# A change to a kernel

A Trainium2 kernel in raw Bass. Each change is traced through the code before it is run; then its result is given, and at the end why.

## The inputs

From the reference program:

~~~python
kernel_name = 'mk_perceiver_d4_seqx_r4_002b12'
~~~

The reference program's inputs, by name, type and shape:

~~~text
x: float32 [8, 64, 256]
ctx_1024: float32 [8, 1601, 256]
fside_SxS2_0: float32 [64, 1601]
mask_Bx1xSxS2_bk0: bool [8, 1, 64, 1601]
mask_BxS2_bk0: bool [8, 1601]
L0_xattn_W_pts: float32 [256, 16]
L0_xattn_b_pts: float32 [16]
L0_xattn_W_w: float32 [256, 16]
L0_xattn_b_w: float32 [16]
L0_xattn_W_k: float32 [256, 256]
L0_xattn_b_k: float32 [256]
L0_xattn_W_v: float32 [256, 256]
L0_xattn_b_v: float32 [256]
L0_xattn_W_o: float32 [256, 256]
L0_xattn_b_o: float32 [256]
L0_attn_w_qkv: float32 [768, 256]
L0_attn_b_qkv: float32 [768]
L0_attn_w_out: float32 [256, 256]
L0_attn_b_out: float32 [256]
L0_ffn_Wr: float32 [256, 8]
L0_ffn_br: float32 [8]
L0_ffn_W_up: float32 [4, 256, 682]
L0_ffn_b_up: float32 [4, 682]
L0_ffn_W_down: float32 [8, 682, 256]
L0_ffn_b_down: float32 [8, 256]
L1_xattn_W_q: float32 [256, 256]
L1_xattn_W_k: float32 [256, 256]
L1_xattn_W_v: float32 [256, 256]
L1_xattn_W_proj: float32 [256, 256]
L1_xattn_b_proj: float32 [256]
L1_attn_ln0_g: float32 [256]
L1_attn_ln0_b: float32 [256]
L1_attn_pre_g: float32 [256]
L1_attn_pre_b: float32 [256]
L1_attn_post_g: float32 [256]
L1_attn_post_b: float32 [256]
L1_attn_tm_decay: float32 [1024]
L1_attn_tm_first: float32 [1024]
L1_attn_tm_mix_k: float32 [256]
L1_attn_tm_mix_v: float32 [256]
L1_attn_tm_mix_r: float32 [256]
L1_attn_tm_Wk: float32 [256, 1024]
L1_attn_tm_Wv: float32 [256, 1024]
L1_attn_tm_Wr: float32 [256, 1024]
L1_attn_tm_Wo: float32 [1024, 256]
L1_attn_cm_mix_k: float32 [256]
L1_attn_cm_mix_r: float32 [256]
L1_attn_cm_Wk: float32 [256, 1024]
L1_attn_cm_Wv: float32 [1024, 256]
L1_attn_cm_Wr: float32 [256, 256]
L1_ffn_w_freq_real: float32 [256, 256]
L1_ffn_w_freq_imag: float32 [256, 256]
L1_ffn_bias: float32 [256]
L2_xattn_g1: float32 [256]
L2_xattn_b1: float32 [256]
L2_xattn_g2: float32 [256]
L2_xattn_b2: float32 [256]
L2_xattn_Wq: float32 [256, 1024]
L2_xattn_Wkv: float32 [256, 2048]
L2_xattn_Wout: float32 [1024, 256]
L2_attn_rkv_w: float32 [1536, 256]
L2_attn_out_w: float32 [256, 512]
L2_attn_time_decay: float32 [256]
L2_attn_time_first: float32 [256]
L2_attn_time_decay_rev: float32 [256]
L2_attn_time_first_rev: float32 [256]
L2_ffn_router_w: float32 [8, 256]
L2_ffn_expert_gate: float32 [8, 256, 512]
L2_ffn_expert_up: float32 [8, 256, 512]
L2_ffn_expert_down: float32 [8, 512, 256]
L2_ffn_shared_gate: float32 [256, 512]
L2_ffn_shared_up: float32 [256, 512]
L2_ffn_shared_down: float32 [512, 256]
L3_xattn_Wq: float32 [256, 256]
L3_xattn_bq: float32 [256]
L3_xattn_Wk: float32 [256, 256]
L3_xattn_Wv: float32 [256, 256]
L3_xattn_Wo: float32 [256, 256]
L3_xattn_bo: float32 [256]
L3_xattn_scale_mul_log: float32 [1, 16, 1, 1]
L3_attn_Wq: float32 [256, 1024]
L3_attn_Wk: float32 [256, 256]
L3_attn_Wv: float32 [256, 256]
L3_attn_Wo: float32 [1024, 256]
L3_ffn_gate_w: float32 [32, 256]
L3_ffn_gate_bias: float32 [32]
L3_ffn_w_gate: float32 [32, 128, 256]
L3_ffn_w_up: float32 [32, 128, 256]
L3_ffn_w_down: float32 [32, 256, 128]
L3_ffn_sh_gate: float32 [256, 256]
L3_ffn_sh_up: float32 [256, 256]
L3_ffn_sh_down: float32 [256, 256]
~~~

## The kernel

This version passes the check below. Parts that the changes do not touch are left out, as marked.

~~~python
from contextlib import ExitStack
import concourse.bass as bass
from concourse import mybir
F32 = mybir.dt.float32
F16 = mybir.dt.float16
I32 = mybir.dt.int32
U32 = mybir.dt.uint32
U8 = mybir.dt.uint8
BF16 = mybir.dt.bfloat16
ALU = mybir.AluOpType
ACT = mybir.ActivationFunctionType
AX = mybir.AxisListType
P = 128
B, S, D = 8, 64, 256
TOK = B * S
NT = TOK // P
# ... lines 17 to 23 left out
class Link:
    def __init__(self, sem):
        self.sem, self.n, self.loop = sem, 0, None
    def on(self, eng):
        self.eng = eng
        return self
# ... lines 30 to 34 left out
        self.loop, self.first = (i, per), self.n
# ... lines 36 to 39 left out
class Stages:
    def __init__(self, sem, names):
        self.sem, self.at = sem, {n: i + 1 for i, n in enumerate(names)}
    def wait(self, eng, name):
        eng.wait_ge(self.sem, self.at[name])
    def end(self, ins, name):
        assert name in self.at
        ins.then_inc(self.sem, 1)
class Core:
# ... lines 49 to 54 left out
        self.PS = ctx.enter_context(nc.psum_tensor("PS", [P, 8, BANK], F32))
# ... lines 56 to 63 left out
        self.pool_link = Link(self.sem("pool_link"))
    def sb(self, ctx, name, shape, dt=F32):
        return ctx.enter_context(self.nc.sbuf_tensor(name, shape, dt))
    def warm(self, bank, n):
        for _ in range(n):
            self.nc.tensor.matmul(self.PS[:, bank, :], self.hot[:, 0:P], self.hot[:], start=True, stop=True)
# ... lines 70 to 74 left out
    def sem(self, name):
        sem = self.nc.alloc_semaphore(name)
        self.sems.setdefault(name.split("_")[0], []).append(sem)
        return sem
# ... lines 79 to 88 left out
class Norm:
    def __init__(self, k, ctx, name, n=NT, runs=1):
        self.k, self.n, self.runs = k, n, runs
        self.first, self.roots, self.waits = k.norms, 0, 0
# ... lines 93 to 99 left out
    def root(self, act, scale=1.0, eps=0):
        k, link = self.k, self.k.act_link.on(act)
        self.roots += 1
        act.wait_ge(k.norm_spread, self.first + self.roots)
        link(k.nc.scalar.activation(self.rstd[:], self.mv[:, :, 1], ACT.Ln, bias=k.eps[:, eps:eps + 1], scale=scale))
        k.nc.scalar.activation(self.rstd[:], self.rstd[:], ACT.Exp, scale=-0.5).then_inc(k.norm_rooted, 1)
    def refine(self, link, scale=1.0, eps=LN_EPS):
        v = self.k.nc.vector
        self.waits += 1
        link.eng.wait_ge(self.k.norm_spread, self.first + self.waits)
        v.tensor_scalar(self.var[:], self.mv[:, :, 1], scale, eps, ALU.mult, ALU.add)
        link.eng.wait_ge(self.k.norm_rooted, self.first + self.waits)
# ... lines 112 to 114 left out
    def run(self, nc, link, dst, src, part=P, steps=("moments", "inverse", "scaling"), paced=None):
# ... lines 116 to 169 left out
    loaded = k.sem("latents_loaded")
# ... lines 171 to 201 left out
def layer_0_xattn(k):
    nc, PS, ins = k.nc, k.PS, k.ins
# ... lines 204 to 207 left out
    SCALE = 2.0 ** 6
    SLOTS = 3
    k.l0a_weights = SphereWeights(k)
    sem = lambda n: k.sem("l0x_" + n)
    st = Stages(sem("stage"), ["query", "query_psum", "query_t", "logits", "biased", "tanh", "picked", "weights_shift", "weights_exp",
# ... lines 213 to 220 left out
    with ExitStack() as c:
        sb = lambda n, shape, dt=F32: k.sb(c, "l0x_" + n, shape, dt)
# ... lines 223 to 238 left out
        first = sb("first", [P, NT])
# ... lines 240 to 264 left out
        with nc.Block() as block:
# ... lines 266 to 378 left out
            def _(act):
                act.preload_act_table_set("exp_and_others")
                act.wait_ge(kv_loaded, 32)
                nc.scalar.activation(w_kvh[:], w_kv[:], ACT.Copy, scale=SCALE).then_inc(kv_high, 1)
# ... lines 383 to 423 left out
            def _(dve):
# ... lines 425 to 431 left out
                v.scalar_tensor_tensor(w_kvl[:], w_kv[:], SCALE, w_kvh[:], ALU.mult, ALU.subtract).then_inc(kv_low, 1)
                st.wait(dve, "logits")
# ... lines 434 to 461 left out
                def low(n):
# ... lines 463 to 465 left out
                    v.tensor_tensor(flat(rl[:, n % 2, :, :, :]), PS[:, n % 2, :], flat(rh[:, n % 2, :, :, :]),
                                    ALU.subtract).then_inc(r_low, 1)
                def score(n):
# ... lines 469 to 475 left out
                def level(t):
# ... lines 477 to 482 left out
                    v.tensor_tensor(below[:], e, emax[:].unsqueeze(1).to_broadcast([P, NP, H]), ALU.subtract).then_inc(scored, 1)
# ... lines 484 to 488 left out
                def weigh(t, part):
                    dve.wait_ge(v_copied, (t + 1) * PAIRS)
                    at = slice(part * QUARTER, (part + 1) * QUARTER)
                    mine = heads(val[:, t % SLOTS, at, :])
# ... lines 493 to 508 left out
                def add(t):
                    dve.wait_ge(projected, t + 1)
                    if t == 0:
                        dve.wait_ge(x_biased, 1)
                    v.tensor_tensor(k.X[:, t, :], k.X[:, t, :], PS[:, Y_BANK, t % 2 * D:(t % 2 + 1) * D], ALU.add).then_inc(added, 1)
# ... lines 514 to 548 left out
class SphereWeights:
    SCALE = 2.0 ** 6
    def __init__(self, k):
        self.k, self.ctx = k, ExitStack()
        sb = lambda n, shape, dt=F32: k.sb(self.ctx, "l0a_" + n, shape, dt)
        self.w = sb("w_qkv", [P, NC, 3 * D])
        self.wh = sb("w_qkv_h", [P, NC, 3 * D], F16)
        self.wl = sb("w_qkv_l", [P, NC, 3 * D], F16)
# ... lines 557 to 559 left out
        self.loaded, self.rest_loaded = k.sem("l0a_w_loaded"), k.sem("l0a_rest_loaded")
# ... lines 561 to 568 left out
    def split_high(self, act):
        act.wait_ge(self.loaded, 16)
        self.k.nc.scalar.activation(self.wh[:], self.w[:], ACT.Copy, scale=self.SCALE).then_inc(self.high_made, 1)
    def split_low(self, dve):
        dve.wait_ge(self.high_made, 1)
        self.k.nc.vector.scalar_tensor_tensor(self.wl[:], self.w[:], self.SCALE, self.wh[:], ALU.mult,
                                              ALU.subtract).then_inc(self.split_made, 1)
def layer_0_attn(k):
    nc, PS, w = k.nc, k.PS, k.l0a_weights
    DH = D // H
    R = H // 2
    HB = B // 2
# ... lines 581 to 583 left out
    TOP = GAIN * GAIN
# ... lines 585 to 587 left out
    sem = lambda n: k.sem("l0a_" + n)
    paced = sem("paced")
    normed, turned, x_high, x_low = sem("normed"), sem("turned"), sem("x_high"), sem("x_low")
    qk_made, qk_biased, squared, scaled = sem("qk_made"), sem("qk_biased"), sem("squared"), sem("scaled")
# ... lines 592 to 594 left out
    logs, ratio, angle, distance, score = sem("logs"), sem("ratio"), sem("angle"), sem("distance"), sem("score")
# ... lines 596 to 598 left out
    with ExitStack() as c:
        sb = lambda n, shape, dt=F32: k.sb(c, "l0a_" + n, shape, dt)
        pair = lambda n, shape, dt=F32: [sb(f"{n}{h}", shape, dt) for h in range(2)]
        xn = sb("xn", [P, NT, D])
        xh = sb("xh", [P, NC, TOK], F16)
        xl = sb("xl", [P, NC, TOK], F16)
# ... lines 605 to 627 left out
        mine = lambda t, h: t[:, h * HB:(h + 1) * HB, :].rearrange("p b n -> p (b n)")
# ... lines 629 to 632 left out
        with nc.Block() as block:
# ... lines 634 to 648 left out
            def _(pe):
# ... lines 650 to 665 left out
                for t in range(NT):
                    pe.wait_ge(x_low, t // HT + 1)
                    project(PS[:, t, :], t, slice(0, 2 * D)).then_inc(qk_made, 1)
# ... lines 669 to 686 left out
                def scores(b):
# ... lines 688 to 699 left out
                pe.wait_ge(scaled, 1)
                k.warm(SPARE, 12)
                pe.wait_ge(blank, 1)
                for h in range(2):
                    pe.wait_ge(stacked_high, h + 1)
                    pe.wait_ge(stacked_low, h + 1)
                    if h == 0:
# ... lines 707 to 714 left out
                        scores(1).then_inc(scored, 1)
# ... lines 716 to 718 left out
                        scores(3).then_inc(scored, 1)
                    else:
# ... lines 721 to 724 left out
                        scores(5).then_inc(scored, 1)
                        scores(6)
                        scores(7).then_inc(scored, 1)
# ... lines 728 to 733 left out
                pe.wait_ge(score, 1)
# ... lines 735 to 772 left out
            def _(act):
# ... lines 774 to 784 left out
                def high(h):
                    act.wait_ge(scaled, h + 1)
# ... lines 787 to 801 left out
                def both_logs(h):
                    act.wait_ge(clipped, h + 1)
                    nc.scalar.activation(mine(g, h), mine(a, h), ACT.Ln, bias=one[:], scale=-1.0 / TOP).then_inc(logs, 1)
                    act.wait_ge(logs, 2 * h + 1)
                    nc.scalar.activation(mine(a, h), mine(a, h), ACT.Ln, bias=one[:], scale=1.0 / TOP).then_inc(logs, 1)
# ... lines 807 to 822 left out
                for h in range(2):
                    nc.scalar.activation(mine(g, h), mine(g, h), ACT.Arctan).then_inc(angle, 1)
                act.preload_act_table_set("natural_log_exp_and_others")
                for h in range(2):
                    act.wait_ge(distance, h + 1)
                    link(nc.scalar.activation(mine(g, h), mine(g, h), ACT.Ln, bias=far[:], scale=4.0))
                    for p0, p1 in UNITS:
                        if 2 * p0 // HB == h:
                            nc.scalar.activation(few(a, p0, p1), few(g, p0, p1), ACT.Exp, scale=-3.2).then_inc(score, 1)
# ... lines 832 to 837 left out
            def _(dve):
# ... lines 839 to 843 left out
                for h in range(2):
                    at = slice(h * HT * P, (h + 1) * HT * P)
                    dve.wait_ge(x_high, h + 1)
                    v.tensor_tensor(xl[:, :, at], PS[:, 6 + h, :].rearrange("p (c n) -> p c n", c=NC), xh[:, :, at],
                                    ALU.subtract).then_inc(x_low, 1)
# ... lines 849 to 862 left out
                def scale(h):
                    v.tensor_tensor(heads(qn[h]), heads(qk[h]), rn[:, h, :].unsqueeze(2).to_broadcast([P, 2 * HT * H, DH]),
                                    ALU.mult).then_inc(scaled, 1)
# ... lines 866 to 911 left out
                for h in range(2):
                    dve.wait_ge(logs, 2 * h + 2)
                    v.tensor_tensor(mine(g, h), mine(g, h), mine(a, h), ALU.subtract).then_inc(ratio, 1)
# ... lines 915 to 930 left out
                for u, (p0, p1) in enumerate(UNITS):
                    dve.wait_ge(score, u + 1)
# ... lines 933 to 962 left out
def layer_0_ffn(k):
    nc, PS, ins = k.nc, k.PS, k.ins
    E, F, G = 8, 682, 4
    TOP = TOK // E
# ... lines 967 to 972 left out
    st = Stages(k.sem("l0f_stage"), ["xn", "xn_psum", "xn_t", "logits", "shifted", "exped", "prob", "prob_psum",
                                     "rank_t", "rank_psum", "rank"])
    loaded = k.sem("l0f_loaded")
    up_loaded = [k.sem(f"l0f_up_loaded{g}") for g in range(G)]
    down_loaded = [k.sem(f"l0f_down_loaded{g}") for g in range(G)]
# ... lines 978 to 984 left out
    with ExitStack() as c:
        sb = lambda n, shape, dt=F32: k.sb(c, f"l0f_{n}", shape, dt)
# ... lines 987 to 992 left out
        xn = sb("xn", [P, NT, D])
        xnT = sb("xnT", [P, NC, TOK])
# ... lines 995 to 1002 left out
        order = sb("order", [P, TOP])
# ... lines 1004 to 1011 left out
        with nc.Block() as block:
# ... lines 1013 to 1035 left out
            def _(pe):
# ... lines 1037 to 1040 left out
                st.wait(pe, "xn_t")
# ... lines 1042 to 1110 left out
                pe.wait_ge(turned_read, G)
# ... lines 1112 to 1122 left out
            def _(act):
                act.preload_act_table_set("natural_log_exp_and_others")
                norm.root(act)
                st.wait(act, "xn_psum")
# ... lines 1127 to 1152 left out
            def _(dve):
# ... lines 1154 to 1156 left out
                st.wait(dve, "logits")
                logits = PS[:, 2, 0:NT * E].rearrange("p (t e) -> p t e", e=E)
# ... lines 1159 to 1180 left out
                for t in range(NT):
                    v.tensor_tensor(pick[:, t, :, :], order[:].unsqueeze(1).to_broadcast([P, E, TOP]),
                                    rank[:, t, :].unsqueeze(2).to_broadcast([P, E, TOP]), ALU.is_equal).then_inc(picks, 1)
# ... lines 1184 to 1201 left out
        sb = lambda n, shape, dt=F32: k.sb(self.ctx, "l2x_" + n, shape, dt)
# ... lines 1203 to 1207 left out
        self.loaded = [k.sem(f"l2x_ctx_loaded{s}") for s in range(2)]
# ... lines 1209 to 1213 left out
        to, of, sem = self.rows[:, b % 2, :, :], self.k.ins["ctx_1024"][b], self.loaded[b % 2]
# ... lines 1215 to 1239 left out
        at = lambda t: self.rows[:, b % 2, t, :]
# ... lines 1241 to 1251 left out
def layer_1_ffn(k):
    nc, PS, ins = k.nc, k.PS, k.ins
    st = Stages(k.sem("l1f_stage"), ["xn", "xn_psum", "xn_t", "left", "left_copied", "both", "both_copied",
                                     "projected", "added"])
    loaded = k.sem("l1f_loaded")
    paced = k.sem("l1f_paced")
    with ExitStack() as c:
# ... lines 1259 to 1264 left out
        xn = k.sb(c, "l1f_xn", [P, NT, D])
        xnT = k.sb(c, "l1f_xnT", [P, NC, TOK])
# ... lines 1267 to 1269 left out
        with nc.Block() as block:
# ... lines 1271 to 1277 left out
            def _(pe):
# ... lines 1279 to 1283 left out
                st.wait(pe, "xn_t")
# ... lines 1285 to 1301 left out
                st.end(project_tokens(k, two_banks(k, 6), [xnT[:, j, :] for j in range(NC)],
                                      [m[:, j, :] for j in range(NC)], bias[:]), "projected")
            @block.scalar
            def _(act):
                act.preload_act_table_set("natural_log_exp_and_others")
                norm.root(act)
                st.wait(act, "xn_psum")
                st.end(nc.scalar.activation(xnT[:], PS[:, 0:2, :], ACT.Copy), "xn_t")
# ... lines 1310 to 1315 left out
            def _(dve):
                link = k.dve_link.on(dve)
# ... lines 1318 to 1324 left out
class ExpertUnits:
    RING, SPLIT = 4, 4
    SCALE = 2.0 ** 8
    def __init__(self, k, c, name, weights, routed, per):
        self.k, self.weights = k, weights
        total, width = weights.shape[0], weights.shape[2]
        self.order = list(range(routed, total)) + list(range(routed))
        self.total, self.shared = total, total - routed
        self.group = [0 if v < self.shared else 1 + (v - self.shared) // per for v in range(total)]
        self.first = [v == 0 or self.group[v] != self.group[v - 1] for v in range(total)]
        self.last = [v == total - 1 or self.group[v] != self.group[v + 1] for v in range(total)]
        self.loaded = [k.sem(f"{name}_unit_loaded{q}") for q in range(self.RING)]
        self.w_high, self.w_low = k.sem(name + "_w_high"), k.sem(name + "_w_low")
        self.gate_made, self.up_made, self.down_made = (k.sem(f"{name}_{s}") for s in ("gate_made", "up_made", "down_made"))
        self.silu_made, self.hidden_made = k.sem(name + "_silu_made"), k.sem(name + "_hidden_made")
        self.h_high, self.h_low, self.summed = (k.sem(f"{name}_{s}") for s in ("h_high", "h_low", "summed"))
        sb = lambda n, shape, dt=F32: k.sb(c, f"{name}_{n}", shape, dt)
# ... lines 1342 to 1348 stand in the diff
        self.hl = [sb(f"hidden_l{q}", [P, TOK], F16) for q in range(2)]
    def load_weights(self, sp):
        for v in range(self.total):
            if v >= self.RING:
                sp.wait_ge(self.w_low, v - self.RING + 1)
            sp.dma_start(self.w[v % self.RING][:], self.weights[self.order[v]]).then_inc(self.loaded[v % self.RING], 16)
    def split_high(self, act, v):
# ... lines 1356 to 1373 stand in the diff
        if v >= 2:
            pe.wait_ge(self.hidden_made, v - 1)
        for part, made in ((0, self.gate_made), (1, self.up_made)):
            terms = [(w, x, j) for w, x in ((self.wh, xh), (self.wh, xl), (self.wl, xh)) for j in range(NC)]
            for i, (w, x, j) in enumerate(terms):
                at = (part * NC + j) * P
                last = self.k.nc.tensor.matmul(PS[:, 2 * q + part, :], w[s][:, at:at + P], x[:, j, :], start=(i == 0),
                                               stop=(i == len(terms) - 1))
            last.then_inc(made, 1)
    def down(self, pe, v):
        q, s, g = v % 2, v % self.SPLIT, self.group[v]
        pe.wait_ge(self.h_low, v + 1)
        if self.first[v] and g >= 2:
            pe.wait_ge(self.summed, g - 1)
        for t in range(NT):
            out = two_banks(self.k, 4 + 2 * (g % 2))[t]
            at = slice(t * P, (t + 1) * P)
            for i, (h, w) in enumerate(((self.hh, self.wh), (self.hh, self.wl), (self.hl, self.wh))):
                last = self.k.nc.tensor.matmul(out, h[q][:, at], w[s][:, 2 * NC * P:], start=(self.first[v] and t % 2 == 0 and i == 0),
                                               stop=(self.last[v] and i == 2), skip_group_check=True)
        last.then_inc(self.down_made, 1)
    def gate(self, act, v):
        q = v % 2
        act.wait_ge(self.gate_made, v + 1)
        if v >= 2:
            act.wait_ge(self.hidden_made, v - 1)
        self.k.nc.scalar.activation(self.silu[q][:], self.k.PS[:, 2 * q, :], ACT.Silu,
                                    scale=1.0 / self.SCALE).then_inc(self.silu_made, 1)
    def hidden_high(self, act, v):
        q = v % 2
        act.wait_ge(self.hidden_made, v + 1)
        if v >= 2:
            act.wait_ge(self.down_made, v - 1)
        self.k.nc.scalar.activation(self.hh[q][:], self.hidden[q][:], ACT.Copy).then_inc(self.h_high, 1)
    def hide(self, dve, v):
        q = v % 2
        dve.wait_ge(self.silu_made, v + 1)
        dve.wait_ge(self.up_made, v + 1)
        if v >= 2:
            dve.wait_ge(self.h_high, v - 1)
        self.k.nc.vector.tensor_tensor(self.hidden[q][:], self.silu[q][:], self.k.PS[:, 2 * q + 1, :],
                                       ALU.mult).then_inc(self.hidden_made, 1)
    def hidden_low(self, dve, v):
        q = v % 2
        dve.wait_ge(self.h_high, v + 1)
        if v >= 2:
            dve.wait_ge(self.down_made, v - 1)
        self.k.nc.vector.tensor_tensor(self.hl[q][:], self.hidden[q][:], self.hh[q][:], ALU.subtract).then_inc(self.h_low, 1)
    def add(self, dve, v, gates):
        if not self.last[v]:
            return
        k, g = self.k, self.group[v]
        bank = 4 + 2 * (g % 2)
        dve.wait_ge(self.down_made, v + 1)
        if g > 0:
            dve.wait_ge(self.summed, g)
        if g == 0:
            flat = k.X[:].rearrange("p t d -> p (t d)")
            last = k.nc.vector.scalar_tensor_tensor(flat, k.PS[:, bank:bank + 2, :].rearrange("p b n -> p (b n)"),
                                                    self.SCALE ** -2, flat, ALU.mult, ALU.add)
        else:
            for t in range(NT):
                last = k.nc.vector.scalar_tensor_tensor(k.X[:, t, :], two_banks(k, bank)[t], gates[:, t, g - 1:g], k.X[:, t, :],
                                                        ALU.mult, ALU.add)
        last.then_inc(self.summed, 1)
def layer_2_ffn(k):
# ... lines 1440 to 1448 stand in the diff
        xn = k.sb(c, "l2f_xn", [P, NT, D])
        xnT = k.sb(c, "l2f_xnT", [P, NC, TOK])
        xh, xl, xsh, xsl = (k.sb(c, "l2f_" + n, [P, NC, TOK], F16) for n in ("xh", "xl", "xsh", "xsl"))
        logits = k.sb(c, "l2f_logits", [P, NT, E])
        best = k.sb(c, "l2f_best", [P, NT, 8])
        where = k.sb(c, "l2f_where", [P, NT, 8], U32)
        where_f = k.sb(c, "l2f_where_f", [P, NT])
        score = k.sb(c, "l2f_score", [P, NT])
        order_i = k.sb(c, "l2f_order_i", [P, E], I32)
        order = k.sb(c, "l2f_order", [P, E])
        gates = k.sb(c, "l2f_gates", [P, NT, E])
        act_tick = k.sb(c, "l2f_act_tick", [1, 1])
        norm = Norm(k, c, "l2f_norm")
        units = ExpertUnits(k, c, "l2f", ins["L2_ffn_units"], E * PER, PER)
        N, SH = units.total, units.shared
        with nc.Block() as block:
# ... lines 1465 to 1469 left out
            def _(pool):
                link = k.pool_link.on(pool)
                link(nc.gpsimd.iota(order_i[:], [[1, E]], base=0, channel_multiplier=0))
                link(nc.gpsimd.tensor_copy(order[:], order_i[:]))
                units.split_low(pool, 0, 2)
                st.wait(pool, "top")
                st.end(nc.gpsimd.tensor_copy(where_f[:], where[:, :, 0]), "score")
                units.split_low(pool, 2, N)
            @block.tensor
            def _(pe):
# ... lines 1480 to 1491 stand in the diff
                units.down(pe, 0)
                st.wait(pe, "scaled")
                for b in range(NC):
                    for t in range(NT):
                        last = nc.tensor.transpose(PS[:, 6 + b, t * P:(t + 1) * P], xn[:, t, b * P:(b + 1) * P], k.ident[:])
                st.end(last, "scaled_psum")
                for v in range(2, N):
                    if v == SH:
                        st.wait(pe, "scaled_low")
                    units.up(pe, v, xh if v < SH else xsh, xl if v < SH else xsl)
                    units.down(pe, v - 1)
                units.down(pe, N - 1)
            @block.scalar
            def _(act):
# ... lines 1506 to 1525 stand in the diff
                for v in range(2, N + 1):
                    units.hidden_high(act, v - 1)
                    if v < N:
                        units.gate(act, v)
                    if v + 2 < N:
                        units.split_high(act, v + 2)
            @block.vector
            def _(dve):
                link = k.dve_link.on(dve)
# ... lines 1535 to 1541 stand in the diff
                    last = v_.max(best[:, t, :], logits[:, t, :])
                link(last)
                for t in range(NT):
                    last = v_.max_index(where[:, t, :], best[:, t, :], logits[:, t, :])
                st.end(last, "top")
# ... lines 1547 to 1568 stand in the diff
        w_r = k.sb(c, "l3f_w_r", [P, NC, E])
        b_r = k.sb(c, "l3f_b_r", [P, E])
        xn = k.sb(c, "l3f_xn", [P, NT, D])
        xnT = k.sb(c, "l3f_xnT", [P, NC, TOK])
        xh, xl = (k.sb(c, "l3f_" + n, [P, NC, TOK], F16) for n in ("xh", "xl"))
        scores = k.sb(c, "l3f_scores", [P, NT, E])
        sc = k.sb(c, "l3f_sc", [P, NT, G, PER])
        hi = k.sb(c, "l3f_hi", [P, NT, G, 2])
        lo = k.sb(c, "l3f_lo", [P, NT, G, 2])
        group = k.sb(c, "l3f_group", [P, NT, G])
        other = k.sb(c, "l3f_other", [P, NT, G])
        before = k.sb(c, "l3f_before", [P, G, G])
        beats = k.sb(c, "l3f_beats", [P, NT, G, G])
        ties = k.sb(c, "l3f_ties", [P, NT, G, G])
        kept = k.sb(c, "l3f_kept", [P, NT, G])
# ... lines 1584 to 1586 left out
        gates = k.sb(c, "l3f_gates", [P, NT, E])
        TAKEN = -1e30
        norm = Norm(k, c, "l3f_norm")
        units = ExpertUnits(k, c, "l3f", ins["L3_ffn_units"], E, 1)
        N = units.total
        with nc.Block() as block:
# ... lines 1593 to 1597 left out
            @block.gpsimd
            def _(pool):
                link = k.pool_link.on(pool)
                link(nc.gpsimd.memset(before[:], 1.0))
                nc.gpsimd.affine_select(out=before[:], in_=before[:], compare_op=ALU.is_ge, fill=0.0, base=-1,
                                        pattern=[[1, G], [-1, G]], channel_multiplier=0).then_inc(before_made, 1)
                units.split_low(pool, 0, N)
            @block.tensor
            def _(pe):
# ... lines 1607 to 1623 stand in the diff
            def _(act):
# ... lines 1625 to 1634 stand in the diff
                units.gate(act, 0)
                units.split_high(act, 2)
                for v in range(1, N + 1):
                    units.hidden_high(act, v - 1)
                    if v < N:
                        units.gate(act, v)
                    if v + 2 < N:
                        units.split_high(act, v + 2)
            @block.vector
            def _(dve):
                link = k.dve_link.on(dve)
# ... lines 1646 to 1654 stand in the diff
                flat = sc[:].rearrange("p t g n -> p t (g n)")
                link(v.tensor_tensor(flat, scores[:], b_r[:].unsqueeze(1).to_broadcast([P, NT, E]), ALU.add))
                v.tensor_tensor(hi[:], sc[:, :, :, 0:2], sc[:, :, :, 2:4], ALU.max)
# ... lines 1658 to 1672 stand in the diff
                                     ALU.mult))
# ... lines 1674 to 1681 stand in the diff
                                     ALU.mult))
                for t in range(NT):
                    last = v.max(best[:, t, :], flat[:, t, :])
                link(last)
# ... lines 1686 to 1691 stand in the diff
                link(v.reciprocal(wsum[:], wsum[:]))
# ... lines 1693 to 1699 stand in the diff
                    units.add(dve, u - 2, gates)
                units.add(dve, N - 1, gates)
def layer_1_attn(k):
    nc, PS, ins = k.nc, k.PS, k.ins
    HU = 4 * D
    J = HU // P
    CLAMP, EPS = 60.0, 1e-8
    sem = lambda n: k.sem("l1a_" + n)
    decays = Stages(sem("decay_stage"), ["starts", "rate", "decay", "fades"])
# ... lines 1709 to 1719 left out
    with ExitStack() as c:
# ... lines 1721 to 1724 left out
        first = k.sb(c, "l1a_first", [P, J])
# ... lines 1726 to 1730 left out
        xnT = k.sb(c, "l1a_xnT", [P, NC, TOK])
# ... lines 1732 to 1764 left out
        with nc.Block() as block:
# ... lines 1766 to 1865 left out
            def _(act):
# ... lines 1867 to 1890 left out
                for j in range(J):
# ... lines 1892 to 1903 left out
                    nc.scalar.activation(rwkv[:, j, :], kv[:, j % 2, :], ACT.Copy, scale=first[:, j:j + 1]).then_inc(num_begun, 1)
# ... lines 1905 to 1987 left out
def layer_2_attn(k):
    nc, PS, ins = k.nc, k.PS, k.ins
    HIGH = 1e38
    GROUPS = 2 * NC
    st = Stages(k.sem("l2a_stage"), ["xn_psum", "added"])
    rates_loaded, w_loaded, w_o_loaded = (k.sem(f"l2a_{s}_loaded") for s in ("rates", "w", "w_o"))
    filled, paced, scaled, turned_act, turned_dve = (k.sem(f"l2a_{s}") for s in ("filled", "paced", "scaled",
# ... lines 1995 to 2001 left out
    R, K, V = range(3)
    with ExitStack() as c:
        sb = lambda name, shape, dt=F32: k.sb(c, "l2a_" + name, shape, dt)
# ... lines 2005 to 2011 left out
        xn = sb("xn", [P, NT, D])
        xnT = sb("xnT", [P, NC, TOK])
        fresh = sb("fresh", [P, TOK])
        step = sb("step", [P, GROUPS, TOK])
        gate = sb("gate", [P, GROUPS, TOK])
        key = sb("key", [P, 2, TOK])
        val = sb("val", [P, 2, TOK])
        top = sb("top", [P, 1 + TOK])
# ... lines 2020 to 2031 left out
        with nc.Block() as block:
# ... lines 2033 to 2051 left out
            def _(pe):
                k.warm_through_norm(pe, paced, WARM_BANK)
                for t in range(NT):
                    pe.wait_ge(scaled, t + 1)
# ... lines 2056 to 2102 left out
            def _(act):
# ... lines 2104 to 2108 left out
                st.wait(act, "xn_psum")
                nc.scalar.activation(xnT[:, 0, :], PS[:, 0, :], ACT.Copy).then_inc(turned_act, 1)
# ... lines 2111 to 2173 left out
            def _(dve):
# ... lines 2175 to 2177 left out
                for t in range(NT):
                    last = v.tensor_scalar(xn[:, t, :], k.X[:, t, :], norm.mv[:, t, 0:1], norm.rstd[:, t:t + 1],
                                           ALU.subtract, ALU.mult)
                    last.then_inc(scaled, 1)
# ... lines 2182 to 2188 left out
                st.wait(dve, "xn_psum")
                v.tensor_copy(xnT[:, 1, :], PS[:, 1, :]).then_inc(turned_dve, 1)
# ... lines 2191 to 2193 left out
                def compare(g):
# ... lines 2195 to 2201 left out
                    v.tensor_tensor(above[:, g % 2, :], top[:, 0:TOK], key[:, g % 2, :],
                                    ALU.subtract).then_inc(compared, 1)
# ... lines 2204 to 2246 left out
class GroupedWeights:
    SCALE = 2.0 ** 8
    WIDTH = H * 64 + 2 * 4 * 64
    def __init__(self, k):
# ... lines 2251 to 2254 left out
        mine = lambda a: a[:].rearrange("p c n -> p (c n)")[:, 0:NC * self.WIDTH]
        self.flat = [mine(a) for a in (self.ctx32, self.ctxh, self.ctxl)]
        self.w, self.wh, self.wl = (a.rearrange("p (c n) -> p c n", c=NC) for a in self.flat)
        self.loaded, self.split_made = k.sem("l3a_w_loaded"), k.sem("l3a_w_split")
# ... lines 2259 to 2262 left out
    def split(self, pool):
        nc, link = self.k.nc, self.k.pool_link.on(pool)
        w, wh, wl = self.flat
# ... lines 2266 to 2268 left out
        nc.gpsimd.tensor_tensor(wl, w, wh, ALU.subtract).then_inc(self.split_made, 1)
def layer_3_attn(k):
    nc, PS, ins, w = k.nc, k.PS, k.ins, k.l3a_weights
# ... lines 2272 to 2274 left out
    HB = B // 2
# ... lines 2276 to 2279 left out
    sem = lambda n: k.sem("l3a_" + n)
# ... lines 2281 to 2288 left out
    with ExitStack() as c:
        sb = lambda n, shape, dt=F32: k.sb(c, "l3a_" + n, shape, dt)
# ... lines 2291 to 2294 left out
        xn = sb("xn", [P, NT, D])
        xh = sb("xh", [P, NC, TOK], F16)
        xl = sb("xl", [P, NC, TOK], F16)
# ... lines 2298 to 2313 left out
        with nc.Block() as block:
# ... lines 2315 to 2319 left out
            def _(pool):
# ... lines 2321 to 2331 left out
                nc.gpsimd.tensor_tensor(w_vl[:], w_v[:], w_vh[:], ALU.subtract).then_inc(v_split, 1)
                nc.gpsimd.memset(v_pair[:], 0.0).then_inc(blank, 1)
            @block.tensor
            def _(pe):
# ... lines 2336 to 2365 left out
                def scores(b):
# ... lines 2367 to 2377 left out
                    for r in range(R):
                        for n, (x, y) in enumerate(((qh, kh), (qh, kl), (ql, kh))):
                            for i in range(2):
                                mine = slice(i * S, (i + 1) * S)
# ... lines 2382 to 2409 left out
                for g in range(KVH):
                    features(PS[:, g, :], H * DH + g * P, slice(0, TOK), lows=2 if g == 0 else None).then_inc(k_made, 1)
# ... lines 2412 to 2439 left out
            def _(act):
# ... lines 2441 to 2447 left out
                def query(h, pair):
                    act.wait_ge(q_made, HB * h + pair + 1)
                    nc.scalar.activation(qh[h][:, 2 * pair:2 * pair + 2, :].rearrange("p r n -> p (r n)"),
                                         PS[:, (4 + pair, pair % 2)[h], :], ACT.Copy,
                                         scale=Q_GAIN * DH ** -0.5 / w.SCALE).then_inc(q_high, 1)
# ... lines 2453 to 2463 left out
                for g in range(KVH):
                    act.wait_ge(k_made, g + 1)
                    nc.scalar.activation(kh[:, g, :], PS[:, g, :], ACT.Copy, scale=K_GAIN / w.SCALE).then_inc(k_high, 1)
# ... lines 2467 to 2489 left out
            def _(dve):
# ... lines 2491 to 2493 left out
                for h in range(2):
                    at = slice(h * HT * P, (h + 1) * HT * P)
                    dve.wait_ge(x_high, h + 1)
                    v.tensor_tensor(xl[:, :, at], PS[:, 6 + h, :].rearrange("p (c n) -> p c n", c=NC), xh[:, :, at],
                                    ALU.subtract).then_inc(x_low, 1)
                def query(h, pair):
                    dve.wait_ge(q_high, HB * h + pair + 1)
                    flat = lambda a: a[h][:, 2 * pair:2 * pair + 2, :].rearrange("p r n -> p (r n)")
                    v.scalar_tensor_tensor(flat(ql), PS[:, (4 + pair, pair % 2)[h], :], Q_GAIN * DH ** -0.5 / w.SCALE, flat(qh),
                                           ALU.mult, ALU.subtract).then_inc(q_low, 1)
                def shift(b):
# ... lines 2505 to 2507 left out
                    v.tensor_tensor(rows(p[:, b, :]), got, rmax[:, b, :].unsqueeze(2).to_broadcast([P, R, S]),
                                    ALU.subtract).then_inc(shifted, 1)
# ... lines 2510 to 2516 left out
                for g in range(KVH):
                    dve.wait_ge(k_high, g + 1)
                    v.scalar_tensor_tensor(kl[:, g, :], PS[:, g, :], K_GAIN / w.SCALE, kh[:, g, :], ALU.mult,
                                           ALU.subtract).then_inc(k_low, 1)
# ... lines 2521 to 2553 left out
def context_attention(k, name, normed, finished, later=None):
    nc, PS, ins = k.nc, k.PS, k.ins
    DH = D // H
    R = H // 2
    F = 2 * DH
# ... lines 2559 to 2570 left out
    STEPS = KT * G2
# ... lines 2572 to 2582 left out
    R_, E, O_, P_ = ("R", 0, 0), ("E", 0, 0), ("O", 0, 0), ("P", 0, 0)
    if normed:
# ... lines 2585 to 2589 left out
        first = [("Q", 0, 0), ("K", 0, 0), ("K", 0, 1), ("N", 0, 0), ("N", 0, 1), ("I", 0, 0), ("Z", 0, 0), ("I", 0, 1), ("U", 0, 0),
# ... lines 2591 to 2593 left out
    else:
# ... lines 2595 to 2597 left out
        first = [("Q", 0, 0), ("K", 0, 0), ("K", 0, 1), ("K", 1, 0), ("K", 1, 1), ("Y", 0, 0), ("V", 0, 0), ("V", 1, 0),
# ... lines 2599 to 2609 left out
    order = prepared + [it for b in range(B) for s in range(STEPS) for it in at_step(b, s)] + tail
# ... lines 2611 to 2615 left out
    st = Stages(k.sem(name + "_stage"), ["xn", "xn_psum", "xn_t", "q", "q_free", "q_three"])
    loaded = {n: k.sem(f"{name}_loaded_{n}") for n in ("k", "q", "v", "rest")}
# ... lines 2618 to 2633 left out
    if normed:
        q_scales = Stages(k.sem(name + "_q_scale_stage"), ["ln_in", "ln", "exp_in", "exp"])
# ... lines 2636 to 2639 left out
    with ExitStack() as c_:
        sb = lambda n, shape, dt=F32: k.sb(c_, f"{name}_{n}", shape, dt)
        w = sb("w", [P, 4, NC, D])
        wh = sb("wh", [P, 2, NC, D], F16)
        wl = sb("wl", [P, 2, NC, D], F16)
        b_o = sb("b_o", [P, D])
        xn = sb("xn", [P, NT, D])
        xnT = sb("xnT", [P, NC, TOK])
# ... lines 2648 to 2707 left out
        with nc.Block() as block:
# ... lines 2709 to 2765 left out
            def _(pool):
# ... lines 2767 to 2774 left out
                def split_weights(j, of):
# ... lines 2776 to 2778 left out
                    nc.gpsimd.tensor_tensor(wl[:, j, :, :], w[:, 1 + j, :, :], wh[:, j, :, :], ALU.subtract).then_inc(w_parts, 1)
# ... lines 2780 to 2799 left out
                def split_keys(b):
                    if b == 0:
                        pool.wait_ge(const_rows, 16)
                    for c in range(NC):
                        for h, (at, n) in enumerate(halves):
# ... lines 2805 to 2811 left out
                            nc.gpsimd.tensor_tensor(kl[:, c, at:at + n], k32[:, at:at + n], kh[:, c, at:at + n],
                                                    ALU.subtract).then_inc(key_low, 1)
# ... lines 2814 to 2821 left out
                for b in range(1, B):
# ... lines 2823 to 2826 left out
                    nc.gpsimd.tensor_tensor(ctxl[:], ctx32[:], ctxh[:], ALU.subtract).then_inc(ctx_parts, 1)
# ... lines 2828 to 2836 left out
            def _(pe):
# ... lines 2838 to 2841 left out
                def item(it):
# ... lines 2843 to 2845 left out
                    if kind == "Q":
                        st.wait(pe, "xn_t")
# ... lines 2848 to 3271 left out
def layer_2_xattn(k):
    nc, PS, ins = k.nc, k.PS, k.ins
# ... lines 3274 to 3276 left out
    U = B * R
# ... lines 3278 to 3310 left out
    st = Stages(k.sem("l2x_stage"), ["lat", "lat_psum", "lat_first", "lat_rest", "added"])
    paced, tokens_high, tokens_low = k.sem("l2x_paced"), k.sem("l2x_tokens_high"), k.sem("l2x_tokens_low")
    loaded = {n: k.sem(f"l2x_loaded_{n}") for n in ("q", "k", "rest")}
# ... lines 3314 to 3325 left out
    with ExitStack() as c_:
        sb = lambda n, shape, dt=F32: k.sb(c_, f"l2x_{n}", shape, dt)
# ... lines 3328 to 3365 left out
        with nc.Block() as block:
# ... lines 3367 to 3424 left out
            def _(pool):
# ... lines 3426 to 3436 left out
                def split_high(b, j):
                    n, p, of, high, _ = part_of(b, j)
                    pool.wait_ge(rows_made, NP_ * b + j + 1)
                    for at in pieces(b, n):
                        i = at.stop - at.start
                        last = nc.gpsimd.tensor_tensor(high[:, at], of[:, at],
                                                       one[0:p, at].unsqueeze(2).unsqueeze(3).to_broadcast([p, i, NC, P]), ALU.mult)
                    last.then_inc(rows_high, 1)
# ... lines 3445 to 3461 left out
            def _(pe):
# ... lines 3463 to 3486 left out
                def scores(u):
# ... lines 3488 to 3671 left out
            def _(dve):
# ... lines 3673 to 3690 left out
                def score(u):
# ... lines 3692 to 3860 left out
def build(nc, ins, out, which=None):
# ... lines 3862 to 3879 left out
~~~

## The check

Each version is built for the chip and then run in the instruction-level simulator with its race detector on. The run must end, and the outputs must be finite and agree with the reference within bounds. A version can fail by a data race, a semaphore race, a deadlock, NaN or inf, wrong values, a read of memory that it has not written, or a refusal by the build. The simulator fills memory that was never written with NaN and refuses most reads of bytes that still belong to an earlier tile.

## Change 1, to the kernel above

~~~diff
--- before.py
+++ after.py
@@ -1342,7 +1342,6 @@
         self.w = [sb(f"unit{q}", [P, width]) for q in range(self.RING)]
         self.wh = [sb(f"unit_h{q}", [P, width], F16) for q in range(self.SPLIT)]
         self.wl = [sb(f"unit_l{q}", [P, width], F16) for q in range(self.SPLIT)]
-        self.scale = sb("scale", [P, 1])
         self.silu = [sb(f"silu{q}", [P, TOK]) for q in range(2)]
         self.hidden = [sb(f"hidden{q}", [P, TOK]) for q in range(2)]
         self.hh = [sb(f"hidden_h{q}", [P, TOK], F16) for q in range(2)]
@@ -1356,18 +1355,16 @@
         act.wait_ge(self.loaded[v % self.RING], 16 * (v // self.RING + 1))
         if v >= self.SPLIT:
             act.wait_ge(self.down_made, v - self.SPLIT + 1)
-        self.k.nc.scalar.activation(self.wh[v % self.SPLIT][:], self.w[v % self.RING][:], ACT.Copy,
-                                    scale=self.SCALE).then_inc(self.w_high, 1)
+        w, wh = self.w[v % self.RING][:], self.wh[v % self.SPLIT][:]
+        self.k.nc.scalar.activation(wh, w, ACT.Copy, scale=self.SCALE)
+        self.k.nc.scalar.activation(w, w, ACT.Copy, scale=self.SCALE).then_inc(self.w_high, 1)
     def split_low(self, pool, first, end):
-        link = self.k.pool_link.on(pool)
-        if first == 0:
-            link(self.k.nc.gpsimd.memset(self.scale[:], self.SCALE))
         for v in range(first, end):
-            w = self.w[v % self.RING][:]
+            w, wh, wl = self.w[v % self.RING], self.wh[v % self.SPLIT], self.wl[v % self.SPLIT]
             pool.wait_ge(self.w_high, v + 1)
-            link(self.k.nc.gpsimd.tensor_tensor(w, w, self.scale[:].to_broadcast(list(w.shape)), ALU.mult))
-            self.k.nc.gpsimd.tensor_tensor(self.wl[v % self.SPLIT][:], w, self.wh[v % self.SPLIT][:],
-                                           ALU.subtract).then_inc(self.w_low, 1)
+            for at in (slice(0, 3 * P), slice(3 * P, 6 * P)):
+                last = self.k.nc.gpsimd.tensor_tensor(wl[:, at], w[:, at], wh[:, at], ALU.subtract)
+            last.then_inc(self.w_low, 1)
     def up(self, pe, v, xh, xl):
         PS, q, s = self.k.PS, v % 2, v % self.SPLIT
         pe.wait_ge(self.w_low, v + 1)
@@ -1440,9 +1437,10 @@
     nc, PS, ins = k.nc, k.PS, k.ins
     E, FF = 8, 512
     PER = FF // P
-    st = Stages(k.sem("l2f_stage"), ["xn", "xn_psum", "xn_t", "xn_low", "logits", "top", "score", "scaled", "scaled_psum",
+    st = Stages(k.sem("l2f_stage"), ["xn", "xn_psum", "xn_f32", "xn_t", "logits", "top", "score", "scaled", "scaled_psum",
                                      "scaled_t", "scaled_low"])
-    loaded = k.sem("l2f_loaded")
+    loaded, xn_low = k.sem("l2f_loaded"), k.sem("l2f_xn_low")
+    gates_made = k.sem("l2f_gates_made")
     paced = k.sem("l2f_paced")
     with ExitStack() as c:
         w_r = k.sb(c, "l2f_w_r", [P, NC, E])
@@ -1480,12 +1478,13 @@
                 k.warm_through_norm(pe, paced, 7)
                 st.wait(pe, "xn")
                 st.end(to_feature_major(k, xn, 0), "xn_psum")
-                k.warm(7, 6)
-                st.wait(pe, "xn_low")
+                k.warm(7, 4)
+                st.wait(pe, "xn_f32")
                 pe.wait_ge(loaded, 16)
                 st.end(project_tokens(k, [PS[:, 6, t * E:(t + 1) * E] for t in range(NT)],
                                       [xnT[:, j, :] for j in range(NC)], [w_r[:, j, :] for j in range(NC)]),
                        "logits")
+                pe.wait_ge(xn_low, 1)
                 units.up(pe, 0, xh, xl)
                 units.up(pe, 1, xh, xl)
                 k.warm(7, 5)
@@ -1506,20 +1505,21 @@
                 act.preload_act_table_set("natural_log_exp_and_others")
                 norm.root(act)
                 units.split_high(act, 0)
+                st.wait(act, "xn_psum")
+                st.end(nc.scalar.activation(xnT[:], PS[:, 0:2, :], ACT.Copy), "xn_f32")
+                st.wait(act, "xn_f32")
+                st.end(nc.scalar.activation(xh[:], PS[:, 0:2, :], ACT.Copy), "xn_t")
                 units.split_high(act, 1)
-                st.wait(act, "xn_psum")
-                nc.scalar.activation(xnT[:], PS[:, 0:2, :], ACT.Copy)
-                st.end(nc.scalar.activation(xh[:], PS[:, 0:2, :], ACT.Copy), "xn_t")
                 st.wait(act, "score")
                 link = k.act_link.on(act)
                 link(nc.scalar.activation(score[:], best[:, :, 0], ACT.Sigmoid))
+                units.split_high(act, 2)
+                units.gate(act, 0)
+                units.hidden_high(act, 0)
+                units.gate(act, 1)
                 for t in range(NT):
                     last = nc.scalar.activation(xn[:, t, :], xn[:, t, :], ACT.Copy, scale=score[:, t:t + 1])
                 st.end(last, "scaled")
-                units.gate(act, 0)
-                units.split_high(act, 2)
-                units.hidden_high(act, 0)
-                units.gate(act, 1)
                 units.split_high(act, 3)
                 st.wait(act, "scaled_psum")
                 st.end(nc.scalar.activation(xsh[:], PS[:, 6:8, :], ACT.Copy), "scaled_t")
@@ -1535,7 +1535,7 @@
                 v_ = nc.vector
                 st.end(norm.run(nc, link, xn, k.X, paced=paced), "xn")
                 st.wait(dve, "xn_t")
-                st.end(v_.tensor_tensor(xl[:], PS[:, 0:2, :], xh[:], ALU.subtract), "xn_low")
+                v_.tensor_tensor(xl[:], PS[:, 0:2, :], xh[:], ALU.subtract).then_inc(xn_low, 1)
                 st.wait(dve, "logits")
                 link(v_.tensor_copy(logits[:].rearrange("p t e -> p (t e)"), PS[:, 6, 0:NT * E]))
                 for t in range(NT):
@@ -1547,22 +1547,28 @@
                 units.hide(dve, 0)
                 units.hidden_low(dve, 0)
                 units.hide(dve, 1)
-                st.wait(dve, "score")
-                for t in range(NT):
-                    v_.tensor_scalar(gates[:, t, :], order[:], where_f[:, t:t + 1], units.SCALE ** -2, ALU.is_equal, ALU.mult)
-                st.wait(dve, "scaled_t")
-                st.end(v_.tensor_tensor(xsl[:], PS[:, 6:8, :], xsh[:], ALU.subtract), "scaled_low")
                 for v in range(2, N + 1):
                     units.hidden_low(dve, v - 1)
+                    if v == 3:
+                        st.wait(dve, "scaled_t")
+                        st.end(v_.tensor_tensor(xsl[:], PS[:, 6:8, :], xsh[:], ALU.subtract), "scaled_low")
                     if v < N:
                         units.hide(dve, v)
+                    if v == 2:
+                        st.wait(dve, "score")
+                        v_.tensor_tensor(gates[:], order[:].unsqueeze(1).to_broadcast([P, NT, E]),
+                                         where_f[:].unsqueeze(2).to_broadcast([P, NT, E]), ALU.is_equal).then_inc(gates_made, 1)
+                        dve.wait_ge(gates_made, 1)
+                        v_.tensor_scalar(gates[:], gates[:], units.SCALE ** -2, None, ALU.mult).then_inc(gates_made, 1)
+                        dve.wait_ge(gates_made, 2)
                     units.add(dve, v - 2, gates)
                 units.add(dve, N - 1, gates)
 def layer_3_ffn(k):
     nc, PS, ins = k.nc, k.PS, k.ins
     E, G, TOP_G, SCALE = 32, 8, 4, 2.5
     PER = E // G
-    st = Stages(k.sem("l3f_stage"), ["xn", "xn_psum", "xn_t", "xn_low", "logits", "scores"])
+    st = Stages(k.sem("l3f_stage"), ["xn", "xn_psum", "xn_f32", "xn_t", "logits", "scores"])
+    xn_low = k.sem("l3f_xn_low")
     loaded, before_made = k.sem("l3f_loaded"), k.sem("l3f_before_made")
     paced = k.sem("l3f_paced")
     with ExitStack() as c:
@@ -1607,17 +1613,16 @@
                 k.warm_through_norm(pe, paced, 7)
                 st.wait(pe, "xn")
                 st.end(to_feature_major(k, xn, 0), "xn_psum")
-                k.warm(7, 6)
-                st.wait(pe, "xn_low")
+                k.warm(7, 4)
+                st.wait(pe, "xn_f32")
                 pe.wait_ge(loaded, 16 * 2)
                 st.end(project_tokens(k, [PS[:, 6, t * E:(t + 1) * E] for t in range(NT)],
                                       [xnT[:, j, :] for j in range(NC)], [w_r[:, j, :] for j in range(NC)]),
                        "logits")
+                pe.wait_ge(xn_low, 1)
                 units.up(pe, 0, xh, xl)
                 for v in range(1, N):
                     units.up(pe, v, xh, xl)
-                    if v == 1:
-                        k.warm(7, 8)
                     units.down(pe, v - 1)
                 units.down(pe, N - 1)
             @block.scalar
@@ -1625,10 +1630,11 @@
                 act.preload_act_table_set("natural_log_exp_and_others")
                 norm.root(act)
                 units.split_high(act, 0)
+                st.wait(act, "xn_psum")
+                st.end(nc.scalar.activation(xnT[:], PS[:, 0:2, :], ACT.Copy), "xn_f32")
+                st.wait(act, "xn_f32")
+                st.end(nc.scalar.activation(xh[:], PS[:, 0:2, :], ACT.Copy), "xn_t")
                 units.split_high(act, 1)
-                st.wait(act, "xn_psum")
-                nc.scalar.activation(xnT[:], PS[:, 0:2, :], ACT.Copy)
-                st.end(nc.scalar.activation(xh[:], PS[:, 0:2, :], ACT.Copy), "xn_t")
                 st.wait(act, "logits")
                 st.end(nc.scalar.activation(scores[:].rearrange("p t e -> p (t e)"), PS[:, 6, 0:NT * E],
                                             ACT.Sigmoid), "scores")
@@ -1646,9 +1652,10 @@
                 v = nc.vector
                 st.end(norm.run(nc, link, xn, k.X, paced=paced), "xn")
                 st.wait(dve, "xn_t")
-                st.end(v.tensor_tensor(xl[:], PS[:, 0:2, :], xh[:], ALU.subtract), "xn_low")
+                v.tensor_tensor(xl[:], PS[:, 0:2, :], xh[:], ALU.subtract).then_inc(xn_low, 1)
                 units.hide(dve, 0)
                 units.hidden_low(dve, 0)
+                units.hide(dve, 1)
                 st.wait(dve, "scores")
                 dve.wait_ge(loaded, 16 * 2)
                 dve.wait_ge(before_made, 1)
@@ -1658,15 +1665,15 @@
                 link(v.tensor_tensor(lo[:], sc[:, :, :, 0:2], sc[:, :, :, 2:4], ALU.min))
                 v.tensor_tensor(group[:], hi[:, :, :, 0], hi[:, :, :, 1], ALU.max)
                 v.tensor_tensor(other[:], hi[:, :, :, 0], hi[:, :, :, 1], ALU.min)
+                units.hidden_low(dve, 1)
                 link(v.tensor_tensor(kept[:], lo[:, :, :, 0], lo[:, :, :, 1], ALU.max))
                 link(v.tensor_tensor(other[:], other[:], kept[:], ALU.max))
                 link(v.tensor_tensor(group[:], group[:], other[:], ALU.add))
-                for t in range(NT):
-                    mine = group[:, t, :].unsqueeze(2).to_broadcast([P, G, G])
-                    theirs = group[:, t, :].unsqueeze(1).to_broadcast([P, G, G])
-                    v.tensor_tensor(beats[:, t, :, :], theirs, mine, ALU.is_gt)
-                    last = v.tensor_tensor(ties[:, t, :, :], theirs, mine, ALU.is_equal)
-                link(last)
+                mine = group[:].unsqueeze(3).to_broadcast([P, NT, G, G])
+                theirs = group[:].unsqueeze(2).to_broadcast([P, NT, G, G])
+                v.tensor_tensor(beats[:], theirs, mine, ALU.is_gt)
+                link(v.tensor_tensor(ties[:], theirs, mine, ALU.is_equal))
+                units.hide(dve, 2)
                 link(v.tensor_tensor(ties[:].rearrange("p t g n -> p t (g n)"),
                                      ties[:].rearrange("p t g n -> p t (g n)"),
                                      before[:].rearrange("p g n -> p (g n)").unsqueeze(1).to_broadcast([P, NT, G * G]),
@@ -1674,8 +1681,7 @@
                 link(v.tensor_tensor(beats[:], beats[:], ties[:], ALU.add))
                 link(v.tensor_reduce(kept[:], beats[:], AX.X, ALU.add))
                 link(v.tensor_scalar(kept[:], kept[:], float(TOP_G), None, ALU.is_lt))
-                units.hide(dve, 1)
-                units.hidden_low(dve, 1)
+                units.hidden_low(dve, 2)
                 in_group = "p t g n -> p (t g) n"
                 link(v.tensor_tensor(sc[:].rearrange(in_group), sc[:].rearrange(in_group),
                                      kept[:].rearrange("p t g -> p (t g)").unsqueeze(2).to_broadcast([P, NT * G, PER]),
@@ -1686,6 +1692,8 @@
                 for t in range(NT):
                     last = v.match_replace(left[:, t, :], best[:, t, :], flat[:, t, :], TAKEN)
                 link(last)
+                units.add(dve, 0, gates)
+                units.hide(dve, 3)
                 link(v.scalar_tensor_tensor(scores[:], left[:], TAKEN, scores[:], ALU.is_equal, ALU.mult))
                 link(v.tensor_reduce(wsum[:], scores[:], AX.X, ALU.add))
                 link(v.tensor_scalar(wsum[:], wsum[:], 1e-20, None, ALU.add))
@@ -1693,7 +1701,9 @@
                 link(v.tensor_scalar(wsum[:], wsum[:], SCALE * units.SCALE ** -2, None, ALU.mult))
                 link(v.tensor_tensor(gates[:], scores[:],
                                      wsum[:].unsqueeze(2).to_broadcast([P, NT, E]), ALU.mult))
-                for u in range(2, N + 1):
+                units.hidden_low(dve, 3)
+                units.add(dve, 1, gates)
+                for u in range(4, N + 1):
                     if u < N:
                         units.hide(dve, u)
                         units.hidden_low(dve, u)
~~~

### Trace

1. Hunks in order.
- `ExpertUnits`: `self.scale` is dropped, along with the pool memset and multiply.
- `split_high`: ACT writes `wh`, then `w` in place, with `w_high` on the second.
- `split_low`: two pool subtracts over columns 0:384 and 384:768, with `w_low` on the last.
- l2f stages: `xn_low` leaves the chain and `xn_f32` enters before `xn_t`. New semaphores are `xn_low` and `gates_made`.
- l2f PE: 4 warms, a wait on `xn_f32`, the logits into bank 6, then `xn_low` before `up`.
- l2f ACT: `xnT` ends `xn_f32`, `xh` ends `xn_t`. `split_high(1)`, `split_high(2)`, the gates and the `xn` scaling move.
- l2f DVE: `xl` increments `xn_low`. The `xsl` split moves to v==3 and the gates to v==2, in two operations.
- l3f: the same stage change. The warm at v==1 is dropped. `hide`/`hidden_low` 1 to 3 and `add` 0 and 1 are spread through routing, `beats`/`ties` become one 4-D operation each, and the loop starts at 4.

2. `split_high`. Does the in-place scaling clobber `w` before `wh` is made? Both run on ACT, with no wait between them. The first reads each element that the second later overwrites, a write-after-read, and the second reads `w`, not `wh`, so no read-after-write arises. `w_high` sits on the later one. Pool waits `w_high >= v+1` before reading both tensors. At v=4, SP waits `w_low >= 1` before reloading slot 0, which follows pool's read and, through `w_high`, both ACT operations. The reload is closed by `sp.wait_ge(self.w_low, v - self.RING + 1)`.

3. `split_low` coverage. `up` takes columns up to (1*2+1)*128+128 = 512, and `down` takes `2 * NC * P:` = 512 onward as the moving operand for a 256-column output, so the width is 768 = 6P. The two slices cover it exactly. Each Q7 core works on its own partitions in both pieces, and neither reads the other's output. Pool's reuse of `wl` slot 0 at v=4 is held by `w_high >= 5`, behind ACT's `down_made >= 1`. Removing `scale` removes its only reader too.

4. The l2f stage semaphore. Its values are now xn 1, xn_psum 2, xn_f32 3, xn_t 4, logits 5, top 6, score 7. `Stages.end` only does `ins.then_inc(self.sem, 1)`, and `wait` compares with the name's number. A name is therefore sound only if no increment listed after it can arrive before one that its number counts. DVE ends 1 and PE ends 2 after waiting on 1. ACT waits 2 and ends 3. Who may add the fourth?

5. ACT after 3: `st.wait(act, "xn_f32")`, then the `xh` activation with `"xn_t"`. PE after 3: `st.wait(pe, "xn_f32")`, `pe.wait_ge(loaded, 16)`, the projection, and the end of `"logits"`. The projection reads `xnT` and `w_r` and writes bank 6. Nothing printed makes PE wait for `xh`: its `pe.wait_ge(xn_low, 1)` comes after the logits end. ACT and PE both pass at value 3 and are then independent.

6. If the projection finishes first, PE moves the semaphore from 3 to 4. DVE stands at `st.wait(dve, "xn_t")`, that is `>= 4`, and is released while ACT may still be writing `xh`. It then subtracts `xh[:]` into `xl`. In the usual order ACT supplies the 4 and PE the 5. The same wait can thus be met by two different, unordered increments. The body of `project_tokens` is left out, but its call receives no stage and no `xh`, so the printed lines give no order.

7. Did the old chain have this? PE waited `xn_low`, which DVE ended after `xn_t`, so logits always came after both. The changed wait removes exactly that edge. The new ACT self-wait orders ACT's own two increments only and leaves PE alone.

8. l3f repeats it: xn_f32 3, xn_t 4, logits 5. ACT ends `xn_t` after `xh`, PE ends `logits` after `xn_f32` and `loaded >= 32`, and DVE waits `xn_t`. The fourth increment is again open. ACT's own wait for `logits` at 5 needs both, so that one is safe.

9. PSUM around this place. The `xh` read of banks 0 and 1 overlaps logits in bank 6 and warms in bank 7, which are different banks. `up(0)` writes banks 0 and 1 after `xn_low`, so DVE's read is done. In the intended order no collision appears.

10. l2f progress. ACT runs `gate(0)`, `hidden_high(0)`, `gate(1)`, then the scaling. DVE runs `hide(0)`, `hidden_low(0)`, `hide(1)`. PE runs `down(0)` on `h_low >= 1`, then waits `scaled`. At DVE v=2, `hidden_low(1)` needs ACT's `hidden_high(1)`, after `scaled_t`, which is reachable. `hide(2)` needs `up(2)`, and that would need `scaled_low` only if SH were 2, which the printed lines do not settle. With 3 or more shared units, v=3 gives `scaled_low` before `hide(3)`. No deadlock is claimed.

11. l2f gates. The equality write is followed by `wait_ge(gates_made, 1)`, and the scaling by a wait for 2, so both same-engine dependences close before `add`. `order` was completed by a linked pool copy before `score`.

12. l3f progress. `hide(1)` needs `gate(1)`, after `hidden_high(0)`. `hidden_low(1)` needs `h_high >= 2`, reachable once `hidden_made` is 2. `hide(3)` needs `up(3)`, which PE issues after `down(1)`, and `down(1)` needs `h_low >= 2`, already given. With one shared unit, `down(3)` needs `summed >= 2`, supplied by `add(1)` before the loop. The last trip, u=N, only adds. The 4-D `beats` and `ties` have matching shapes, and the linked `ties` comes before its reuse. The `gates` write is linked before `add(1)`.

13. Weighing. Weight splitting, gates and reordered hiding trace clean. The fault met first is the stage semaphore in l2f: `xn_t` at 4 can be supplied by PE's `logits` increment instead of ACT's, repeated in l3f. Its consequence would be an early read of `xh`, but the ambiguous wait comes before that. The expected outcome is a semaphore race reported at DVE's `xn_t` wait.

Verdict before the run: it fails with a semaphore race (chance of passing: 14 in 100).

### Result

The version failed with a semaphore race.

~~~text
SemaphoreRace: DVE (I-21068) waits for semaphore $189 l2f_stage >= 4, which can be met by DVE (I-21066) (incremented it to 1), PE (I-19662) (incremented it to 2), Activation (I-20681) (incremented it to 3), Activation (I-20683) (incremented it to 4) and also by DVE (I-21066) (incremented it to 1), PE (I-19662) (incremented it to 2), Activation (I-20681) (incremented it to 3), PE (I-19676) (incremented it to 5): on hardware the wait may pass after either.
~~~

## Trying a fix

Steps 4 to 8 already found this. DVE (I-21068) waits for `l2f_stage` >= 4; after Activation (I-20681) makes 3, either Activation (I-20683), the `xh` write, or PE (I-19676), the `logits` end, can supply 4. `xh` readiness has to leave the chain, in l3f too, while the projection stays independent of it.

~~~diff
--- before.py
+++ after.py
@@ -1438,7 +1438,7 @@
     E, FF = 8, 512
     PER = FF // P
-    st = Stages(k.sem("l2f_stage"), ["xn", "xn_psum", "xn_f32", "xn_t", "logits", "top", "score", "scaled", "scaled_psum",
+    st = Stages(k.sem("l2f_stage"), ["xn", "xn_psum", "xn_f32", "logits", "top", "score", "scaled", "scaled_psum",
                                      "scaled_t", "scaled_low"])
-    loaded, xn_low = k.sem("l2f_loaded"), k.sem("l2f_xn_low")
+    loaded, xn_parts = k.sem("l2f_loaded"), k.sem("l2f_xn_parts")
     gates_made = k.sem("l2f_gates_made")
     paced = k.sem("l2f_paced")
@@ -1485,5 +1485,5 @@
                                       [xnT[:, j, :] for j in range(NC)], [w_r[:, j, :] for j in range(NC)]),
                        "logits")
-                pe.wait_ge(xn_low, 1)
+                pe.wait_ge(xn_parts, 2)
                 units.up(pe, 0, xh, xl)
                 units.up(pe, 1, xh, xl)
@@ -1509,5 +1509,5 @@
                 st.end(nc.scalar.activation(xnT[:], PS[:, 0:2, :], ACT.Copy), "xn_f32")
                 st.wait(act, "xn_f32")
-                st.end(nc.scalar.activation(xh[:], PS[:, 0:2, :], ACT.Copy), "xn_t")
+                nc.scalar.activation(xh[:], PS[:, 0:2, :], ACT.Copy).then_inc(xn_parts, 1)
                 units.split_high(act, 1)
                 st.wait(act, "score")
@@ -1535,6 +1535,6 @@
                 v_ = nc.vector
                 st.end(norm.run(nc, link, xn, k.X, paced=paced), "xn")
-                st.wait(dve, "xn_t")
-                v_.tensor_tensor(xl[:], PS[:, 0:2, :], xh[:], ALU.subtract).then_inc(xn_low, 1)
+                dve.wait_ge(xn_parts, 1)
+                v_.tensor_tensor(xl[:], PS[:, 0:2, :], xh[:], ALU.subtract).then_inc(xn_parts, 1)
                 st.wait(dve, "logits")
                 link(v_.tensor_copy(logits[:].rearrange("p t e -> p (t e)"), PS[:, 6, 0:NT * E]))
@@ -1568,6 +1568,6 @@
     E, G, TOP_G, SCALE = 32, 8, 4, 2.5
     PER = E // G
-    st = Stages(k.sem("l3f_stage"), ["xn", "xn_psum", "xn_f32", "xn_t", "logits", "scores"])
-    xn_low = k.sem("l3f_xn_low")
+    st = Stages(k.sem("l3f_stage"), ["xn", "xn_psum", "xn_f32", "logits", "scores"])
+    xn_parts = k.sem("l3f_xn_parts")
     loaded, before_made = k.sem("l3f_loaded"), k.sem("l3f_before_made")
     paced = k.sem("l3f_paced")
@@ -1620,5 +1620,5 @@
                                       [xnT[:, j, :] for j in range(NC)], [w_r[:, j, :] for j in range(NC)]),
                        "logits")
-                pe.wait_ge(xn_low, 1)
+                pe.wait_ge(xn_parts, 2)
                 units.up(pe, 0, xh, xl)
                 for v in range(1, N):
@@ -1634,5 +1634,5 @@
                 st.end(nc.scalar.activation(xnT[:], PS[:, 0:2, :], ACT.Copy), "xn_f32")
                 st.wait(act, "xn_f32")
-                st.end(nc.scalar.activation(xh[:], PS[:, 0:2, :], ACT.Copy), "xn_t")
+                nc.scalar.activation(xh[:], PS[:, 0:2, :], ACT.Copy).then_inc(xn_parts, 1)
                 units.split_high(act, 1)
                 st.wait(act, "logits")
@@ -1652,6 +1652,6 @@
                 v = nc.vector
                 st.end(norm.run(nc, link, xn, k.X, paced=paced), "xn")
-                st.wait(dve, "xn_t")
-                v.tensor_tensor(xl[:], PS[:, 0:2, :], xh[:], ALU.subtract).then_inc(xn_low, 1)
+                dve.wait_ge(xn_parts, 1)
+                v.tensor_tensor(xl[:], PS[:, 0:2, :], xh[:], ALU.subtract).then_inc(xn_parts, 1)
                 units.hide(dve, 0)
                 units.hidden_low(dve, 0)
~~~

In both layers `xn_parts` goes to 1 by ACT and to 2 by DVE, which waited for 1; PE's wait for 2 covers both halves. The stage chain becomes `xn_f32` 3, `logits` 4, each increment ordered after the last. No semaphore is added over the failing version. The traced reordering of `hide`, `hidden_low` and `add` shows no cycle; a left-out line that names `xn_t`, or a hidden race behind the first, is the remaining risk. Chance of passing: 85 in 100.

The patched version passed the check.

The run confirms that the patched version ends without a race and with right values; it was not run on a chip. The patch cures the fault: `xn_parts` reaches 1 by ACT and 2 by DVE, and `logits` alone can follow `xn_f32`. PE's projection still need not wait for `xh`. The l3f hunks were not tested alone, so the run does not prove that they were needed. No further printed place needs mending.

## Why change 1 failed

A wait for a count on a shared semaphore stands for a stage only if no increment that it does not count can take the place of one that it does. Here `logits` could take the place of `xn_t`. That follows from `Stages.end`, which adds 1 whatever the name, and from the message's rule that a wait must not be open to two unordered sets of increments.

Before the change PE did `st.wait(pe, "xn_low")`, a stage that DVE ended after `xn_t`, so `logits` came last.

A chip could be harmed: PE's early increment would let DVE subtract an unfinished `xh` into `xl`. Whether PE ever finishes first there is not run.

The trace in hindsight. Steps 4 to 6 decided it, and they hold; step 7 names the removed edge correctly. Step 8's repeat in l3f is supported by the code and mended in the same patch, though the message names only l2f. Step 6 noted that the body of `project_tokens` is left out; the message confirms that no order comes from there. Step 10 left open how many shared units there are; the patched version passed with that loop order unchanged, so in the simulator it does not deadlock. That pass likewise settles, for the simulator, the split weights, gates and reordered hiding of steps 2, 3, 11 and 12.

To carry over. When a stage is inserted into a counting semaphore shared by several engines, or a wait is moved to an earlier stage, check each wait on it: every increment that the wait does not count must be ordered after the wait, or after the increments that it counts. Two increments made in parallel may share the semaphore where every wait meets this rule, as the wait for `logits` at 5 did, which counted both. Where a wait must tell them apart, as the one for `xn_t` had to, and no such order holds, give one of them its own semaphore or a place in another chain, or restore the order.
